# A change to a kernel

A Trainium2 kernel in raw Bass. Each change is traced through the code before it is run; then its result is given, and at the end why.

## The inputs

From the reference program:

~~~python
kernel_name = 'mk_vit_tower_d2_tok_img256_r4_e4b103'
~~~

The reference program's inputs, by name, type and shape:

~~~text
x: float32 [4, 3, 224, 224]
L0_tok_ln1_g: float32 [192]
L0_tok_ln1_b: float32 [192]
L0_tok_W1: float32 [192, 64]
L0_tok_b1: float32 [64]
L0_tok_ln2_g: float32 [64]
L0_tok_ln2_b: float32 [64]
L0_tok_Wp1: float32 [64, 64]
L0_tok_bp1: float32 [64]
L0_tok_lnp_g: float32 [64]
L0_tok_lnp_b: float32 [64]
L0_tok_Wp2: float32 [64, 64]
L0_tok_bp2: float32 [64]
L0_attn_wq: float32 [64, 64]
L0_attn_wk: float32 [64, 64]
L0_attn_wv: float32 [64, 64]
L0_attn_wa: float32 [64, 128]
L0_attn_wg: float32 [64, 64]
L0_attn_wo: float32 [64, 64]
L0_attn_gn_weight: float32 [64]
L0_attn_gn_bias: float32 [64]
L0_attn_bias: float32 [64]
L0_ffn_sW1: float32 [64, 64]
L0_ffn_sb1: float32 [64]
L0_ffn_sW2: float32 [64, 128]
L0_ffn_sb2: float32 [128]
L0_ffn_sW3: float32 [128, 64]
L0_ffn_sb3: float32 [64]
L0_ffn_eW1: float32 [4, 64, 128]
L0_ffn_eb1: float32 [4, 128]
L0_ffn_eW2: float32 [4, 128, 64]
L0_ffn_eb2: float32 [4, 64]
L0_ffn_eW3: float32 [4, 64, 64]
L0_ffn_eb3: float32 [4, 64]
L0_ffn_gW: float32 [64, 4]
L0_ffn_gb: float32 [4]
L1_attn_Q: float32 [8, 32, 64]
L1_attn_K: float32 [8, 32, 64]
L1_attn_VO: float32 [8, 64, 64]
L1_ffn_router_w: float32 [8, 64]
L1_ffn_w1: float32 [8, 64, 64]
L1_ffn_b1: float32 [8, 64]
L1_ffn_w2: float32 [8, 64, 64]
L1_ffn_b2: float32 [8, 64]
~~~

## The kernel

This version passes the check below. Parts that the changes do not touch are left out, as marked.

~~~python
from contextlib import ExitStack
import numpy as np
import concourse.bass as bass
from concourse import mybir
from concourse.alu_op_type import AluOpType as ALU
F32 = mybir.dt.float32
F32R = mybir.dt.float32r
ACT = mybir.ActivationFunctionType
AX = mybir.AxisListType
B, C, IMG, PS = 4, 3, 224, 8
NP = IMG // PS
TOK = NP * NP
HALF = TOK // 2
HCOL = NP // 2
D = 64
FEAT = C * PS * PS
KF = FEAT // 2
REP = 3
EPS = 1e-5
T = 112
NT = TOK // T
HEADS, R = 8, 32
HG = 4
NH = B * HEADS
LEAD = 12
E0, E1 = 4, 8
GT = 98
NGT = HALF // GT
HROWS = 98
GROUPS = 7
class Tally:
    def __init__(self, start=0):
        self.n, self.reg = start, 0
    def one(self):
        self.n += 1
        return 1
    def now(self):
        return self.reg + self.n
    def next(self):
        return self.reg + self.n + 1
def repeat(engine, start, stop, per, body):
    before = {t: t.n for t in per}
    with engine.Fori(start, stop) as i:
        for t, k in per.items():
            t.reg = (i - start) * k if start else i * k
        body(i)
        for t, k in per.items():
            assert t.n - before[t] == k, (t.n - before[t], k)
    for t, k in per.items():
        t.n, t.reg = before[t] + k * (stop - start), 0
TABLE_A = [("ident", 128), ("center", 128), ("mean", 128), ("w1", 2 * D), ("wp1", 128), ("wp2", 128),
# ... lines 52 to 58 left out
TABLE_B = [("ident", 128), ("center", 128), ("mean", 128), ("router", 2 * E1), ("mw1", E1 * 128),
           ("mw2", E1 * 128), ("mb2", 128), ("sel1", E1 * 128), ("idx1", E1), ("mb1", E1)]
def columns(table):
    at, out = 0, {}
    for name, n in table:
        out[name] = (at, at + n)
        at += n
    return out, at
COLS_A, WIDTH_A = columns(TABLE_A)
COLS_B, WIDTH_B = columns(TABLE_B)
def build(nc, x, table_a, table_b, out):
    ctx = ExitStack()
    with ctx:
        def sem(name):
            return ctx.enter_context(nc.semaphore(name))
        def sb(stack, name, shape, dt=F32):
            return stack.enter_context(nc.sbuf_tensor(name, shape, dt))
        wb = sb(ctx, "wb", [128, WIDTH_B])
        H = sb(ctx, "H", [128, B, HALF])
        xhat = sb(ctx, "xhat", [128, B, HALF])
        eps = sb(ctx, "eps", [128, 1])
        VB = sb(ctx, "VB", [128, HEADS, 2 * D + 2])
        XV = sb(ctx, "XV", [T, B, NT, D])
        reg1 = ExitStack()
        X = sb(reg1, "X", [T, C, PS, IMG])
# ... lines 84 to 102 left out
        QKH = sb(reg1, "QKH", [128, 2, B * 2, TOK], F32R)
        QKL = sb(reg1, "QKL", [128, 2, B * 2, TOK], F32R)
        reg2 = ExitStack()
# ... lines 106 to 108 left out
        XF = sb(reg2, "XF", [D, B, TOK])
        reg2.close()
        reg2 = ExitStack()
        Qs = sb(reg2, "Qs", [HROWS, 4, TOK], F32R)
        Ks = sb(reg2, "Ks", [HROWS, 4, TOK], F32R)
        XVs = sb(reg2, "XVs", [T, 4, NT * D])
        VBs = sb(reg2, "VBs", [128, 4, 2 * D + 2])
        PT = sb(reg2, "PT", [T, 2, TOK])
        CT = sb(reg2, "CT", [128, 4 * T])
        mx = sb(reg2, "mx", [T, NT])
        mhl = sb(reg2, "mhl", [T, 2 * NT], F32R)
        mT = sb(reg2, "mT", [2 * NT, T], F32R)
        zi = sb(reg2, "zi", [T, NT])
        part = sb(reg2, "part", [T, NT * D])
        OUT = sb(reg2, "OUT", [T, 2 * B, NT * D])
        reg2.close()
        reg1.close()
        reg1 = ExitStack()
        g1 = sb(reg1, "g1", [128, 2, E1, HALF])
        wT1 = sb(reg1, "wT1", [96, 2, HALF], F32R)
        sel1r = sb(reg1, "sel1r", [96, E1, 128], F32R)
        gate1 = Gate(lambda n, shape, dt=F32: sb(reg1, n, shape, dt), E1)
        sqm = sb(reg1, "sqm", [128, B, HALF])
        rsm = sb(reg1, "rsm", [128, B, HALF])
        OT = sb(reg1, "OT", [T, 2, 4, 128])
        reg1.close()
        row_store = [nc.dram_tensor(f"row_store{n}", (2, TOK), F32, kind="Internal").ap() for n in range(4)]
        P = ctx.enter_context(nc.psum_tensor("P", [128, 8, 512], F32))
        def bank(n, w=HALF):
            return P[:, n, 0:w]
        def A(name, rows=128):
            lo, hi = COLS_A[name]
            return wa[0:rows, lo:hi]
        def Bt(name, rows=128):
            lo, hi = COLS_B[name]
            return wb[0:rows, lo:hi]
        def col(name, n=0, rows=128):
            lo = COLS_A[name][0] + n
            return wa[0:rows, lo:lo + 1]
        def square_buf(S):
            return sqm if S == 5 else sq
        def rstd_buf(S):
            return rsm if S == 5 else rs
# ... lines 152 to 154 left out
        vec_step, act_step = sem("vec_step"), sem("act_step")
# ... lines 156 to 163 left out
        logits_full, expo_in, expo_out, gates_ready = (sem("logits_full"), sem("expo_in"), sem("expo_out"),
                                                       sem("gates_ready"))
        hid_full, hid_done = sem("hid_full"), sem("hid_done")
        wbc_full, wbc_done, moe_full = sem("wbc_full"), sem("wbc_done"), sem("moe_full")
        qk_full, qk_hi, qk_lo = sem("qk_full"), sem("qk_hi"), sem("qk_lo")
        xv_full, xv_done, slots_set = sem("xv_full"), sem("xv_done"), sem("slots_set")
        slot_in = [sem(f"slot_in{s}") for s in range(4)]
        mrow_in = [sem(f"mrow_in{s}") for s in range(4)]
        rows_out = sem("rows_out")
        max_full, max_done, mhl_ready = sem("max_full"), sem("max_done"), sem("mhl_ready")
        st_full, exp_done, av_done, ctx_done = sem("st_full"), sem("exp_done"), sem("av_done"), sem("ctx_done")
        proj_full, proj_done = sem("proj_full"), sem("proj_done")
        sums, join_full = sem("sums"), sem("join_full")
        out_full, out_copied, stored = sem("out_full"), sem("out_copied"), [sem(f"stored{b}") for b in range(B)]
        block = ctx.enter_context(nc.Block())
        H_AFTER = {GATE: 0, MOE0: B, ATT: 2 * B, MOE1: 3 * B}
        def hid_index():
            index, n = {}, 0
            for b in range(B + 1):
                if b >= 1:
# ... lines 184 to 210 left out
        def _(sync):
            for b in range(B):
                sync.dma_start(X[NP * b:NP * (b + 1), :, :, :].rearrange("i c p w -> i c (p w)"),
                               x[b].rearrange("c (i p) w -> i c (p w)", p=PS)).then_inc(pixels_in, 16)
            sync.dma_start(wb[:, :], table_b).then_inc(wb_in, 16)
            for b in range(B):
                sync.wait_ge(normed, 4 * ATT + b + 1)
                for h in range(2):
                    sync.dma_start(XF[:, b, h * HALF:(h + 1) * HALF],
                                   xhat[h * D:(h + 1) * D, b, :]).then_inc(xf_in[b], 16)
            sync.wait_ge(slots_set, 1)
            def fill(i, b, group, s):
                rows = slice(s * R, (s + 1) * R)
                for dst, src in ((Qs[0:R, s, :], QKH[rows, 0, i, :]), (Qs[R:2 * R, s, :], QKH[rows, 0, i, :]),
                                 (Qs[2 * R:3 * R, s, :], QKL[rows, 0, i, :]),
                                 (Ks[0:R, s, :], QKH[rows, 1, i, :]), (Ks[R:2 * R, s, :], QKL[rows, 1, i, :]),
                                 (Ks[2 * R:3 * R, s, :], QKH[rows, 1, i, :])):
                    sync.dma_start(dst.bitcast(F32), src.bitcast(F32)).then_inc(slot_in[s], 16)
                sync.dma_start(XVs[:, s, :], XV[:, b, :, :].rearrange("p t d -> p (t d)")).then_inc(slot_in[s], 16)
                sync.dma_start(VBs[:, s, :], VB[:, group * 4 + s, :]).then_inc(slot_in[s], 16)
            def max_rows(i, s):
                sync.wait_ge(max_done, 8 * (4 * i + s) + 8)
                n = 4 * i + s
                sync.dma_start(row_store[s].rearrange("r (t c) -> (r t) c", c=T), mT[:, :].bitcast(F32)).then_inc(rows_out, 16)
                sync.wait_ge(rows_out, 16 * n + 16)
                sync.dma_start(Qs[96:98, s, :].bitcast(F32), row_store[s]).then_inc(mrow_in[s], 16)
            for s in range(4):
                fill(0, 0, 0, s)
            max_rows(0, 0)
            def heads(i, b, group):
                for s in range(4):
                    max_rows(i + (s == 3), (s + 1) % 4)
                    sync.wait_ge(proj_full, 4 * i + s + 1)
                    fill(i + 1, b, group, s)
            def image(b):
                heads(2 * b, b, 1)
                heads(2 * b + 1, b + 1, 0)
            repeat(sync, 0, B - 1, {}, image)
            heads(2 * B - 2, B - 1, 1)
            for s in range(1, 4):
                max_rows(2 * B - 1, s)
            rows = out.rearrange("b (k i j) d -> b k i j d", k=REP, i=NP)
            for b in range(B):
                sync.wait_ge(out_copied, 2 * (b + 1))
                for k in range(REP):
                    for h in range(2):
                        for jj in range(4):
                            nct = 4 if jj < 2 else 3
                            dst = rows[b, k, :, :, :][:, h * HCOL + jj:h * HCOL + min(jj + 4 * (nct - 1) + 1, HCOL):4, :]
                            sync.dma_start(dst, OT[jj * NP:(jj + 1) * NP, b % 2, 0:nct, h * D:(h + 1) * D]).then_inc(stored[b], 16)
            for b in range(B):
                sync.wait_ge(stored[b], 16 * REP * 8)
        @block.scalar
        def _(scalar):
            scalar.dma_start(wa[:, :], table_a).then_inc(wa_in, 16)
            steps = Tally()
            def deviations(g, p):
                scalar.wait_ge(stats_ready, g + 1)
                nc.scalar.activation(sd[:, p, :], mv[:, p, :, 1], ACT.Sqrt, bias=eps[0:T, :]).then_inc(sd_ready, 1)
            def turned_patches(g, p):
                scalar.wait_ge(turned, g + 1)
                for k in range(2):
                    nc.scalar.activation(xT[:, p, k, :], P[0:KF, 2 * p + k, 0:4 * T], ACT.Identity,
                                         bias=col("ln1_b", k, KF), scale=col("ln1_g", k, KF)).then_inc(xT_ready, 1)
            def tokens_out(g, p):
                scalar.wait_ge(patch_full, g + 1)
                nc.scalar.activation(
                    state.rearrange("p b (j i) -> p b j i", i=NP)[:, :, bass.ds(2 * g, 2), :].rearrange("p b j i -> p j b i"),
                    P[:, 4 + p, 0:2 * T].rearrange("p (j b i) -> p j b i", j=2, b=B), ACT.Identity,
                    bias=col("b1")).then_inc(t0_done, 1)
# ... lines 281 to 285 left out
            def cycle(g, p):
                deviations(g + 1, 1 - p)
                turned_patches(g, p)
                tokens_out(g - 1, 1 - p)
            def two(i):
                cycle(2 * i + 1, 1)
                cycle(2 * i + 2, 0)
# ... lines 293 to 297 left out
            def norm(S):
                for b in range(B):
                    scalar.wait_ge(centred, 4 * S + b + 1)
                    nc.scalar.activation(square_buf(S)[:, b, :], bank(b), ACT.Square).then_inc(squared, 1)
                for b in range(B):
                    scalar.wait_ge(var_full, 4 * S + b + 1)
                    nc.scalar.activation(rstd_buf(S)[:, b, :], bank(4 + b), ACT.Ln, bias=eps[:, :]).then_inc(act_step, steps.one())
                for b in range(B):
                    scalar.wait_ge(act_step, steps.now() - (B - 1 - b))
                    nc.scalar.activation(rstd_buf(S)[:, b, :], rstd_buf(S)[:, b, :], ACT.Exp, scale=-0.5).then_inc(rstd_ready, 1)
            norm(TOK2)
            for b in range(B):
                scalar.wait_ge(main_full, b + 1)
                nc.scalar.activation(state[:, b, :], bank(b), ACT.Identity, bias=col("bp1")).then_inc(t1_ready, 1)
            norm(POOL3)
            for b in range(B):
# ... lines 314 to 316 left out
            for b in range(B):
                scalar.wait_ge(main_full, B + b + 1)
                nc.scalar.activation(H[:, b, :], bank(b), ACT.Identity, bias=col("bp2")).then_inc(h0_ready, 1)
            norm(GATE)
            for b in range(B):
                scalar.wait_ge(main_full, 2 * B + b + 1)
                nc.scalar.activation(act[:, b, :], bank(b), ACT.Silu).then_inc(silu_ready, 1)
            norm(MOE0)
            def exponents(gate, n):
                src, dst = (gate.dif, gate.ex) if n == 0 else (gate.d21, gate.e21)
                nc.scalar.activation(dst, src, ACT.Exp).then_inc(expo_out, 1)
            def hidden(key, dst, func, bias=None, rows=128, width=HALF):
                k = HID[key]
                scalar.wait_ge(hid_full, k + 1)
                nc.scalar.activation(dst, P[0:rows, k % 4, 0:width], func, **({} if bias is None else dict(bias=bias)))\
                  .then_inc(hid_done, 1)
# ... lines 333 to 354 left out
            for b in range(B):
# ... lines 356 to 361 left out
                nc.scalar.activation(XV[:, b, :, 0:D - 1], P[0:T, 4 + b, 0:NT * D].rearrange("p (t d) -> p t d", d=D)[:, :, 0:D - 1],
                                     ACT.Copy).then_inc(xv_done, 1)
            scalar.wait_ge(slots_set, 1)
            def exp_tile(k, p, first):
                scalar.wait_ge(st_full, k + 1)
                if not first:
                    scalar.wait_ge(av_done, k - 1)
                nc.scalar.activation(PT[:, p, :].rearrange("p (c n) -> p c n", c=2), P[0:T, 2 + 2 * p:4 + 2 * p, 0:HALF],
                                     ACT.Exp, scale=float(D) ** -0.5).then_inc(exp_done, 1)
            def context_out(n, first):
                scalar.wait_ge(av_done, 7 * n + 7)
                if not first:
                    scalar.wait_ge(proj_full, n)
                nc.scalar.activation(CT[:, 0:3 * T], P[:, 6, 0:3 * T], ACT.Copy).then_inc(ctx_done, 1)
                nc.scalar.activation(CT[0:D, 3 * T:4 * T], P[0:D, 6, 3 * T:4 * T], ACT.Copy).then_inc(ctx_done, 1)
            def four_heads(i, first=False):
                for s in range(4):
                    for u in range(NT):
                        n, step = 4 * i + s, 7 * s + u
                        exp_tile(7 * n + u, step % 2, first and step < 2)
                        if u == 0 and not (first and s == 0):
                            context_out(n - 1, first and s == 1)
            four_heads(0, True)
            repeat(scalar, 1, 8, {}, four_heads)
            context_out(NH - 1, False)
            norm(MOE1)
            scalar.wait_ge(expo_in, 3)
            exponents(gate1, 0)
            for b in range(B + 1):
                if b >= 1:
                    hidden(("wT1", b - 1), wT1[:, (b - 1) % 2, :], ACT.Copy, rows=96)
                if b < B:
                    if b >= 2:
                        scalar.wait_ge(moe_full, B + b - 1)
                    for e in range(E1):
                        hidden(("g1", b, e), g1[:, b % 2, e, :], ACT.Gelu, Bt("mb1")[:, e:e + 1])
            for b in range(B):
                scalar.wait_ge(out_full, b + 1)
                if b >= 2:
                    scalar.wait_ge(stored[b - 2], 16 * REP * 8)
                nc.scalar.activation(OT[:, b % 2, 0:3, :], P[0:T, 4 + b % 2, 0:3 * 128].rearrange("p (c n) -> p c n", c=3),
                                     ACT.Copy).then_inc(out_copied, 1)
                nc.scalar.activation(OT[0:56, b % 2, 3, :], P[0:56, 4 + b % 2, 3 * 128:4 * 128], ACT.Copy).then_inc(out_copied, 1)
        @block.tensor
        def _(pe):
            def mm(dst, lhsT, rhs, start=True, stop=True, **more):
                return nc.tensor.matmul(dst, lhsT, rhs, start=start, stop=stop, **more)
            pe.wait_ge(wa_in, 16)
            for h in range(2):
                last = mm(P[h * D:(h + 1) * D, 7, 0:HEADS * D], A("fold", D), A("vo", D))
            last.then_inc(vo_full, 1)
            def turn(g, p):
                pe.wait_ge(xn_ready, g + 1)
                for q in range(4):
                    for k in range(2):
                        last = nc.tensor.transpose(P[0:KF, 2 * p + k, q * T:(q + 1) * T], xn[:, p, q, k * KF:(k + 1) * KF],
                                                   A("ident", T)[:, 0:T])
                last.then_inc(turned, 1)
            def project(g, p):
                pe.wait_ge(xT_ready, 2 * g + 2)
                w1 = A("w1", KF).rearrange("p (k d) -> p k d", k=2)
                for k in range(2):
                    for h in range(2):
                        last = mm(P[h * D:(h + 1) * D, 4 + p, 0:2 * T], w1[:, k, :], xT[:, p, k, 2 * T * h:2 * T * (h + 1)],
                                  k == 0, k == 1)
                last.then_inc(patch_full, 1)
            turn(0, 0)
            def two(i):
                turn(2 * i + 1, 1)
                project(2 * i, 0)
                turn(2 * i + 2, 0)
                project(2 * i + 1, 1)
            repeat(pe, 0, 3, {}, two)
            project(6, 0)
            def norm(S, src, source, count):
                for b in range(B):
                    pe.wait_ge(source, count(b))
                    mm(bank(b), Bt("center"), src[:, b, :]).then_inc(centred, 1)
                for b in range(B):
                    pe.wait_ge(squared, 4 * S + b + 1)
                    mm(bank(4 + b), Bt("mean"), square_buf(S)[:, b, :]).then_inc(var_full, 1)
            pe.wait_ge(wb_in, 16)
            pe.wait_ge(vb_ready, 1)
            norm(TOK2, state, t0_done, lambda b: GROUPS)
            for b in range(B):
                pe.wait_ge(normed, 4 * TOK2 + b + 1)
                mm(bank(b), A("wp1"), xhat[:, b, :]).then_inc(main_full, 1)
            norm(POOL3, state, t1_ready, lambda b: b + 1)
            for b in range(B):
                pe.wait_ge(silu_ready, b + 1)
                mm(bank(b), A("wp2"), act[:, b, :]).then_inc(main_full, 1)
            norm(GATE, H, h0_ready, lambda b: b + 1)
            for b in range(B):
                pe.wait_ge(normed, 4 * GATE + b + 1)
                mm(bank(b), A("wg"), xhat[:, b, :]).then_inc(main_full, 1)
            pe.wait_ge(woy_ready, 1)
            for b in range(B):
                pe.wait_ge(silu_ready, B + b + 1)
                mm(bank(4 + b), woy[:, :], act[:, b, :]).then_inc(main_full, 1)
            norm(MOE0, H, h_ready, lambda b: b + 1)
            def logits(weights, E, S):
                pe.wait_ge(normed, 4 * S + B)
                for b in range(B):
                    for ct in range(NGT):
                        at = (b * NGT + ct) * 2 * E
                        last = mm(P[0:GT, 4, at:at + 2 * E], xhat[:, b, ct * GT:(ct + 1) * GT], weights)
                last.then_inc(logits_full, 1)
            def bank_of(key, first):
                k = HID[key]
                if k - 4 >= first:
                    pe.wait_ge(hid_done, k - 3)
                return k % 4
            def gate_rows(key, wsp, b, first):
                n = bank_of(key, first)
                for ct in range(NGT):
                    last = nc.tensor.transpose(P[0:96, n, ct * GT:(ct + 1) * GT], wsp[:, b * NGT + ct, :].bitcast(F32),
                                               Bt("ident", GT)[:, 0:GT])
                last.then_inc(hid_full, 1)
# ... lines 480 to 483 left out
            def first_layer(b):
                for e in range(E0):
                    for h in range(2):
                        mm(bank(bank_of(("l1", b, e, h), 0)), ew1[:, e, h, :], xhat[:, b, :]).then_inc(hid_full, 1)
                mm(bank(bank_of(("s1", b), 0)), A("sw1"), xhat[:, b, :]).then_inc(hid_full, 1)
            def broadcast_gate(sel, rows, n):
                if n >= 2:
                    pe.wait_ge(wbc_done, n - 1)
                mm(bank(5 + n % 2), sel, rows).then_inc(wbc_full, 1)
            logits(A("gw"), E0, MOE0)
            first_layer(0)
            for b in range(B):
# ... lines 496 to 502 left out
                for h in range(2):
                    mm(bank(bank_of(("s2", b, h), 0)), sw2[:, h, :], s1[:, :]).then_inc(hid_full, 1)
                if b == 0:
                    pe.wait_ge(gates_ready, 1)
# ... lines 507 to 527 left out
            for b in range(B):
                pe.wait_ge(normed, 4 * ATT + b + 1)
                for k in range(8):
                    if 8 * b + k >= 4:
                        pe.wait_ge(qk_lo, 8 * b + k - 3)
                    elif b == 0:
                        pe.wait_ge(normed, 4 * ATT + B)
                    mm(bank(k % 4), qk[:, k // 4, k // 2 % 2, k % 2, :], xhat[:, b, :]).then_inc(qk_full, 1)
                pe.wait_ge(xf_in[b], 32)
                for t in range(NT):
                    last = nc.tensor.transpose(P[0:T, 4 + b, t * D:(t + 1) * D], XF[:, b, t * T:(t + 1) * T],
                                               A("ident", D)[:, 0:D])
                last.then_inc(xv_full, 1)
            pe.wait_ge(xv_done, B)
            pe.wait_ge(qk_lo, 8 * B)
            def max_tile(i, s, t, first):
                if t == 0:
                    pe.wait_ge(slot_in[s], 128 * (i + 1))
                if not first:
                    pe.wait_ge(max_done, 8 * (4 * i + s) + t)
                for c in range(2):
                    last = mm(P[0:T, c, 0:HALF], Qs[0:96, s, t * T:(t + 1) * T], Ks[0:96, s, c * HALF:(c + 1) * HALF])
                last.then_inc(max_full, 1)
            def max_turn(i, s):
                pe.wait_ge(mhl_ready, 4 * i + s + 1)
                pe.wait_ge(max_done, 8 * (4 * i + s) + 7)
                nc.tensor.transpose(P[0:2 * NT, 0, 0:T], mhl[:, :].bitcast(F32), Bt("ident", T)[:, 0:T]).then_inc(max_full, 1)
            def score_tile(i, s, u, p, first):
                k = 7 * (4 * i + s) + u
                if u == 0:
                    pe.wait_ge(mrow_in[s], 16 * (i + 1))
                if not first:
                    pe.wait_ge(exp_done, k - 1)
                for c in range(2):
                    last = mm(P[0:T, 2 + 2 * p + c, 0:HALF], Ks[:, s, u * T:(u + 1) * T], Qs[:, s, c * HALF:(c + 1) * HALF])
                last.then_inc(st_full, 1)
            def context_tile(i, s, u, p, first):
                n = 4 * i + s
                if u == 0:
                    if not first:
                        pe.wait_ge(ctx_done, 2 * n)
                pe.wait_ge(exp_done, 7 * n + u + 1)
                tiles = PT[:, p, :].rearrange("p (t c) -> p t c", c=T)
                xv = XVs[:, s, u * D:(u + 1) * D]
                mm(P[0:D, 6, 0:4 * T], xv, tiles[:, 0:7:2, :], u == 0, u == NT - 1)
                mm(P[D:128, 6, 0:3 * T], xv, tiles[:, 1:6:2, :], u == 0, u == NT - 1).then_inc(av_done, 1)
            def head_out(i, s, first):
                n = 4 * i + s
                pe.wait_ge(ctx_done, 2 * n + 2)
                if not first:
                    pe.wait_ge(proj_done, n)
                for k in range(4):
                    w = 2 * D + 2 if k < 3 else D + 1
                    last = mm(P[0:T, 7, k * 130:k * 130 + w], CT[:, k * T:(k + 1) * T], VBs[:, s, 0:w])
                last.then_inc(proj_full, 1)
            def four_heads(i, first=False, final=False):
                for s in range(4):
                    for u in range(NT):
                        step = 7 * s + u
                        score_tile(i, s, u, step % 2, first and step < 2)
                        if not (first and step == 0):
                            before = step - 1
                            context_tile(i if before >= 0 else i - 1, before // 7 % 4, before % 7, before % 2,
                                         first and before < 7)
                        if u == 2:
                            if not (first and s == 0):
                                head_out(i if s else i - 1, (s - 1) % 4, first and s == 1)
                            if not (final and s == 3):
                                max_turn(i + (s == 3), (s + 1) % 4)
                        ahead = step + LEAD
                        if not (final and ahead >= 28):
                            max_tile(i + ahead // 28, ahead // 7 % 4, ahead % 7, False)
            for j in range(LEAD):
                if j == 7:
                    max_turn(0, 0)
                max_tile(0, j // 7, j % 7, j == 0)
            four_heads(0, first=True)
            repeat(pe, 1, 7, {}, four_heads)
            four_heads(7, final=True)
            context_tile(7, 3, 6, 1, False)
            head_out(7, 3, False)
            pe.wait_ge(sums, 3 * 2 * B)
            ident = Bt("ident", T)
            for b in range(B):
                for t in range(NT):
                    lo, hi = t * T, (t + 1) * T
                    pieces = []
# ... lines 615 to 627 left out
            def hidden_layer(b):
                for e in range(E1):
                    mm(bank(bank_of(("g1", b, e), HID1)), mw1[:, e, :], xhat[:, b, :]).then_inc(hid_full, 1)
            hidden_layer(0)
            for b in range(B):
# ... lines 633 to 664 left out
        def _(vector):
            steps = Tally()
            def own():
                vector.wait_ge(vec_step, steps.now())
            nc.vector.memset(eps[:, :], EPS).then_inc(eps_set, 1)
            nc.vector.memset(VB[:, :, :], 0.0).then_inc(vec_step, steps.one())
            nc.vector.memset(XV[:, :, :, :], 1.0)
            def pixels(g, q):
                return X.rearrange("p c r w -> p (c r) w")[:, :, bass.ds((q // 2 * HCOL + 2 * g + q % 2) * PS, PS)]
            def stats(g, p):
                for q in range(4):
                    nc.vector.bn_stats(bst[:, p, q, :], pixels(g, q)).then_inc(vec_step, steps.one())
            def moments(g, p):
                for q in range(4):
                    last = nc.vector.bn_aggr(mv[:, p, q, :], bst[:, p, q, :])
                last.then_inc(stats_ready, 1)
            def apply(g, p):
                vector.wait_ge(sd_ready, g + 1)
                nc.vector.reciprocal(ri[:, p, :], sd[:, p, :]).then_inc(vec_step, steps.one())
                own()
                for q in range(4):
                    last = nc.vector.tensor_scalar(xn[:, p, q, :].rearrange("p (r w) -> p r w", w=PS), pixels(g, q),
                                                   mv[:, p, q, 0:1], ri[:, p, q:q + 1], ALU.subtract, ALU.mult)
                last.then_inc(xn_ready, 1)
# ... lines 689 to 695 left out
            def cycle(g, p):
                stats(g + 1, 1 - p)
                apply(g, p)
                moments(g + 1, 1 - p)
            def two(i):
                cycle(2 * i + 1, 1)
                cycle(2 * i + 2, 0)
# ... lines 703 to 711 left out
            last.then_inc(vb_ready, 1)
            nc.vector.tensor_scalar(ycol[:, :], col("gn_w"), 0.0, col("gn_b"), ALU.mult, ALU.add).then_inc(vec_step, steps.one())
            own()
            nc.vector.tensor_scalar(woy[:, :], A("wo"), ycol[:, :], None, ALU.mult).then_inc(woy_ready, 1)
            nc.vector.tensor_copy(sel0r[:, :, :], A("sel0", 96).rearrange("p (e n) -> p e n", e=E0)).then_inc(sel0_ready, 1)
            def norm(S):
                for b in range(B):
                    vector.wait_ge(rstd_ready, 4 * S + b + 1)
                    ins = nc.vector.tensor_tensor(xhat[:, b, :], bank(b), rstd_buf(S)[:, b, :], ALU.mult)
                    if S == TOK2:
                        ins.then_inc(vec_step, steps.one())
                        own()
                        ins = nc.vector.tensor_scalar(xhat[:, b, :], xhat[:, b, :], col("ln2_g"), col("ln2_b"), ALU.mult, ALU.add)
                    ins.then_inc(normed, 1)
# ... lines 726 to 733 left out
            def tt(o, a, b_, op):
                nc.vector.tensor_tensor(o, a, b_, op).then_inc(vec_step, steps.one())
                own()
            def reduce(o, a, op):
                nc.vector.tensor_reduce(o, a, AX.X, op).then_inc(vec_step, steps.one())
                own()
            def gating(gate, E, bias, idx, pair_softmax, asked):
                N = B * NGT * 2
                wide = [GT, N, E]
                def over(r):
                    return r.unsqueeze(2).broadcast_to(wide)
# ... lines 745 to 752 left out
                reduce(gate.m[:, :], gate.ex, ALU.add)
                nc.vector.reciprocal(gate.m[:, :], gate.m[:, :]).then_inc(vec_step, steps.one())
                own()
                tt(gate.p[:, :, :], gate.ex, over(gate.m[:, :]), ALU.mult)
# ... lines 757 to 759 left out
                for r, s in zip(best, chosen):
# ... lines 761 to 765 left out
                    if r is best[0]:
                        nc.vector.scalar_tensor_tensor(gate.a[:, :, :], s, -2.0, probs, ALU.mult, ALU.add)\
                          .then_inc(vec_step, steps.one())
                        own()
                        probs = gate.a[:, :, :]
                if pair_softmax:
                    nc.vector.tensor_tensor(gate.d21, gate.v2[:, :], gate.v1[:, :], ALU.subtract).then_inc(expo_in, 1)
                    vector.wait_ge(expo_out, asked["exp"] + 1)
                    nc.vector.tensor_scalar(gate.m[:, :], gate.e21, 1.0, None, ALU.add).then_inc(vec_step, steps.one())
                    own()
                    nc.vector.reciprocal(gate.v1[:, :], gate.m[:, :]).then_inc(vec_step, steps.one())
                    own()
                    tt(gate.v2[:, :], gate.e21, gate.v1[:, :], ALU.mult)
                else:
                    tt(gate.m[:, :], gate.v1[:, :], gate.v2[:, :], ALU.add)
                    nc.vector.tensor_scalar(gate.m[:, :], gate.m[:, :], 1e-12, None, ALU.max).then_inc(vec_step, steps.one())
                    own()
                    nc.vector.reciprocal(gate.m[:, :], gate.m[:, :]).then_inc(vec_step, steps.one())
                    own()
                    tt(gate.v1[:, :], gate.v1[:, :], gate.m[:, :], ALU.mult)
# ... lines 786 to 790 left out
                hi, lo = gate.wsp[:, :, 0:2 * E], gate.wsp[:, :, 32:32 + 2 * E]
                nc.vector.tensor_copy(hi, w).then_inc(vec_step, steps.one())
                own()
                nc.vector.tensor_tensor(lo, w, hi.bitcast(F32), ALU.subtract).then_inc(gates_ready, 1)
            nc.vector.memset(gate0.wsp[:, :, :].bitcast(F32), 0.0).then_inc(vec_step, steps.one())
            own()
            gating(gate0, E0, A("gb", GT)[:, 0:E0], A("idx0", GT), True, {"logits": 1, "exp": 1})
            def times_gate(n, buf):
                vector.wait_ge(wbc_full, n + 1)
                nc.vector.tensor_tensor(buf, bank(5 + n % 2), buf, ALU.mult).then_inc(wbc_done, 1)
            for b in range(B):
                for e in range(E0):
                    times_gate(E0 * b + e, h2[:, e, :])
                vector.wait_ge(moe_full, b + 1)
                nc.vector.scalar_tensor_tensor(H[:, b, :], bank(7), col("sb3"), H[:, b, :], ALU.add, ALU.add)\
                  .then_inc(h_ready, 1)
            norm(ATT)
            for n in range(8 * B):
                b, k = n // 8, n % 8
                cols = (slice(None), k // 4, 2 * b + k // 2 % 2, slice(k % 2 * HALF, (k % 2 + 1) * HALF))
                vector.wait_ge(qk_hi, n + 1)
                nc.vector.tensor_tensor(QKL[cols], bank(k % 4), QKH[cols].bitcast(F32), ALU.subtract).then_inc(qk_lo, 1)
            vector.wait_ge(xv_done, B)
            nc.vector.memset(Ks[96:98, :, :].bitcast(F32), 1.0)
            nc.vector.memset(CT[D:128, 3 * T:4 * T], 0.0).then_inc(vec_step, steps.one())
            own()
            nc.vector.memset(CT[0:D, 3 * T:4 * T], 0.0).then_inc(slots_set, 1)
            def row_max(i, s, t):
                vector.wait_ge(max_full, 8 * (4 * i + s) + t + 1)
                nc.vector.tensor_reduce(mx[:, t:t + 1], P[0:T, 0:2, 0:HALF], AX.XY, ALU.max).then_inc(max_done, 1)
            def minus_max(i, s):
                vector.wait_ge(max_done, 8 * (4 * i + s) + 7)
                nc.vector.tensor_scalar(mhl[:, 0:NT], mx[:, :], -1.0, None, ALU.mult).then_inc(vec_step, steps.one())
                own()
                nc.vector.scalar_tensor_tensor(mhl[:, NT:2 * NT], mx[:, :], -1.0, mhl[:, 0:NT].bitcast(F32),
                                               ALU.mult, ALU.subtract).then_inc(mhl_ready, 1)
            def max_rows(i, s):
                vector.wait_ge(max_full, 8 * (4 * i + s) + 8)
                nc.vector.tensor_copy(mT[:, :], P[0:2 * NT, 0, 0:T]).then_inc(max_done, 1)
            def divide(i, s):
                vector.wait_ge(proj_full, 4 * i + s + 1)
                got = P[0:T, 7, 0:NT * (D + 1)].rearrange("p (t d) -> p t d", d=D + 1)
                nc.vector.reciprocal(zi[:, :], got[:, :, D]).then_inc(vec_step, steps.one())
                own()
                over = zi[:, :].unsqueeze(2).broadcast_to([T, NT, D])
                dst = OUT[:, i, :] if s == 0 else part[:, :]
                nc.vector.tensor_tensor(dst.rearrange("p (t d) -> p t d", d=D), got[:, :, 0:D], over, ALU.mult)\
                  .then_inc(proj_done, 1)
                vector.wait_ge(proj_done, 4 * i + s + 1)
                if s:
                    nc.vector.tensor_tensor(OUT[:, i, :], OUT[:, i, :], part[:, :], ALU.add).then_inc(sums, 1)
                    vector.wait_ge(sums, 3 * i + s)
            def four_heads(i, first=False, final=False):
                for s in range(4):
                    for u in range(NT):
                        ahead = 7 * s + u + LEAD
                        if u == 3 and not (first and s == 0):
                            divide(i if s else i - 1, (s - 1) % 4)
                        if u == 2 and not (final and s == 3):
                            max_rows(i + (s == 3), (s + 1) % 4)
                        if not (final and ahead >= 28):
                            row_max(i + ahead // 28, ahead // 7 % 4, ahead % 7)
                            if u == 1:
                                minus_max(i + ahead // 28, ahead // 7 % 4)
            for j in range(LEAD):
                if j == 7:
                    minus_max(0, 0)
                    max_rows(0, 0)
                row_max(0, j // 7, j % 7)
            four_heads(0, first=True)
            repeat(vector, 1, 7, {steps: 4 * 2}, four_heads)
            four_heads(7, final=True)
            divide(7, 3)
            for b in range(B):
                vector.wait_ge(join_full, b + 1)
                nc.vector.tensor_tensor(H[:, b, :], bank(b), H[:, b, :], ALU.add).then_inc(h_ready, 1)
            nc.vector.tensor_copy(sel1r[:, :, :], Bt("sel1", 96).rearrange("p (e n) -> p e n", e=E1)).then_inc(sel1_ready, 1)
            nc.vector.memset(gate1.wsp[:, :, :].bitcast(F32), 0.0).then_inc(vec_step, steps.one())
            own()
            norm(MOE1)
            gating(gate1, E1, None, Bt("idx1", GT), False, {"logits": 2, "exp": 3})
            for b in range(B):
# ... lines 873 to 875 left out
                tt(xhat[:, b, :], bank(7), xhat[:, b, :], ALU.add)
                nc.vector.tensor_tensor(H[:, b, :], xhat[:, b, :], H[:, b, :], ALU.add).then_inc(h_ready, 1)
class Gate:
    def __init__(self, tile, E):
        N = B * NGT * 2
        wide = {n: tile(f"gate{E}_{n}", [GT, N, E]) for n in ("a", "dif", "ex", "p", "s1", "s2")}
        flat = {n: tile(f"gate{E}_{n}", [GT, N]) for n in ("m", "v1", "v2", "d21", "e21")}
        self.a, self.p, self.s1, self.s2 = wide["a"], wide["p"], wide["s1"], wide["s2"]
        self.dif, self.ex = wide["dif"][:, :, :], wide["ex"][:, :, :]
        self.m, self.v1, self.v2 = flat["m"], flat["v1"], flat["v2"]
        self.d21, self.e21 = flat["d21"][:, :], flat["e21"][:, :]
        self.wsp = tile(f"gate{E}_wsp", [GT, B * NGT, 96], F32R)
def kernel(**inputs):
# ... lines 889 to 895 left out
    def table(cols, width, blocks):
        t = np.zeros((128, width), np.float32)
        for name, value in blocks.items():
            lo, hi = cols[name]
            t[0:value.shape[0], lo:hi] = value.reshape(value.shape[0], hi - lo)
        return t
    def diag(w):
        m = np.zeros((128, 2 * w.shape[1]), np.float32)
        m[0:D, 0:w.shape[1]] = w
        m[D:128, w.shape[1]:] = w
        return m
    def side(w):
        m = np.zeros((128, 2, w.shape[1]), np.float32)
        m[0:D, 0] = w
        m[D:128, 1] = w
        return m
    def twice(v):
        return np.concatenate([v, v]).reshape(128, 1)
    def features(v):
        v = v.reshape(PS * PS, C, -1).transpose(1, 0, 2).reshape(2, KF, -1)
        return v.transpose(1, 0, 2)
    def selectors(E):
        m = np.zeros((96, E, 128), np.float32)
        for e in range(E):
            for h in range(2):
                m[h * E + e, e, h * D:(h + 1) * D] = 1
                m[32 + h * E + e, e, h * D:(h + 1) * D] = 1
        return m
    def gate_biases(v):
        E = v.shape[0]
        m = np.zeros((96, 128), np.float32)
        for h in range(2):
            for r in (0, 32):
                m[r + h * E:r + (h + 1) * E, h * D:(h + 1) * D] = v
        return m
# ... lines 931 to 940 left out
    table_a = table(COLS_A, WIDTH_A, common | {
# ... lines 942 to 946 left out
        "sel0": selectors(E0), "gb": np.tile(moe0["gb"], (128, 2)),
        "idx0": np.tile(np.arange(E0, 0, -1, dtype=np.float32), (128, 1)),
# ... lines 949 to 955 left out
    table_b = table(COLS_B, WIDTH_B, common | {
        "router": diag(moe1["router_w"].T), "mw1": np.stack([diag(moe1["w1"][e]) for e in range(E1)], 1),
        "mw2": np.stack([diag(moe1["w2"][e]) for e in range(E1)], 1), "mb2": gate_biases(moe1["b2"]),
        "sel1": selectors(E1), "idx1": np.tile(np.arange(E1, 0, -1, dtype=np.float32), (128, 1)),
# ... lines 960 to 962 left out
    aps = [nc.dram_tensor(n, v.shape, F32, kind="ExternalInput").ap() for n, v in arrays.items()]
    result = nc.dram_tensor("out", (B, REP * TOK, D), F32, kind="ExternalOutput").ap()
# ... lines 965 to 968 left out
~~~

## The check

Each version is built for the chip and then run in the instruction-level simulator with its race detector on. The run must end, and the outputs must be finite and agree with the reference within bounds. A version can fail by a data race, a semaphore race, a deadlock, NaN or inf, wrong values, a read of memory that it has not written, or a refusal by the build. The simulator fills memory that was never written with NaN and refuses most reads of bytes that still belong to an earlier tile. The race detector takes semaphore waits and drains, with what follows from them, as order. Queue order serves between TensorE's matmuls and transposes, except in the row-tile case below; on another engine it does not order a compute instruction's write after an earlier compute instruction's read, whatever the distance. It also counts as data races, when nothing orders them, two engines on one PSUM bank and 32-partition quadrant, reads included; two matmuls from different row tiles of one tiling mode into one bank and quadrant; and two Pool instructions in which different Q7 cores both read or both write the same 16 partitions, the cores being counted from each operand's start partition. A wait on an engine's compute instruction covers its earlier compute instructions. Most reads of SBUF or PSUM bytes last written under another tensor's name are refused, padding included.

## Change 1, to the kernel above

~~~diff
--- before.py
+++ after.py
@@ -22,6 +22,7 @@
 HEADS, R = 8, 32
 HG = 4
 NH = B * HEADS
+TURN = 3
 LEAD = 12
 E0, E1 = 4, 8
 GT = 98
@@ -115,11 +116,12 @@
         VBs = sb(reg2, "VBs", [128, 4, 2 * D + 2])
         PT = sb(reg2, "PT", [T, 2, TOK])
         CT = sb(reg2, "CT", [128, 4 * T])
-        mx = sb(reg2, "mx", [T, NT])
+        mx = sb(reg2, "mx", [T, 2, NT])
+        mxf = sb(reg2, "mxf", [T, NT])
         mhl = sb(reg2, "mhl", [T, 2 * NT], F32R)
         mT = sb(reg2, "mT", [2 * NT, T], F32R)
         zi = sb(reg2, "zi", [T, NT])
-        part = sb(reg2, "part", [T, NT * D])
+        part = sb(reg2, "part", [T, 2, NT * D])
         OUT = sb(reg2, "OUT", [T, 2 * B, NT * D])
         reg2.close()
         reg1.close()
@@ -171,6 +173,7 @@
         mrow_in = [sem(f"mrow_in{s}") for s in range(4)]
         rows_out = sem("rows_out")
         max_full, max_done, mhl_ready = sem("max_full"), sem("max_done"), sem("mhl_ready")
+        turn_full, turn_done = sem("turn_full"), sem("turn_done")
         st_full, exp_done, av_done, ctx_done = sem("st_full"), sem("exp_done"), sem("av_done"), sem("ctx_done")
         proj_full, proj_done = sem("proj_full"), sem("proj_done")
         sums, join_full = sem("sums"), sem("join_full")
@@ -229,7 +232,7 @@
                 sync.dma_start(XVs[:, s, :], XV[:, b, :, :].rearrange("p t d -> p (t d)")).then_inc(slot_in[s], 16)
                 sync.dma_start(VBs[:, s, :], VB[:, group * 4 + s, :]).then_inc(slot_in[s], 16)
             def max_rows(i, s):
-                sync.wait_ge(max_done, 8 * (4 * i + s) + 8)
+                sync.wait_ge(turn_done, 4 * i + s + 1)
                 n = 4 * i + s
                 sync.dma_start(row_store[s].rearrange("r (t c) -> (r t) c", c=T), mT[:, :].bitcast(F32)).then_inc(rows_out, 16)
                 sync.wait_ge(rows_out, 16 * n + 16)
@@ -372,8 +375,7 @@
                 scalar.wait_ge(av_done, 7 * n + 7)
                 if not first:
                     scalar.wait_ge(proj_full, n)
-                nc.scalar.activation(CT[:, 0:3 * T], P[:, 6, 0:3 * T], ACT.Copy).then_inc(ctx_done, 1)
-                nc.scalar.activation(CT[0:D, 3 * T:4 * T], P[0:D, 6, 3 * T:4 * T], ACT.Copy).then_inc(ctx_done, 1)
+                nc.scalar.activation(CT[:, :], P[:, 6, 0:4 * T], ACT.Copy).then_inc(ctx_done, 1)
             def four_heads(i, first=False):
                 for s in range(4):
                     for u in range(NT):
@@ -402,6 +404,16 @@
                 nc.scalar.activation(OT[:, b % 2, 0:3, :], P[0:T, 4 + b % 2, 0:3 * 128].rearrange("p (c n) -> p c n", c=3),
                                      ACT.Copy).then_inc(out_copied, 1)
                 nc.scalar.activation(OT[0:56, b % 2, 3, :], P[0:56, 4 + b % 2, 3 * 128:4 * 128], ACT.Copy).then_inc(out_copied, 1)
+        @block.gpsimd
+        def _(pool):
+            def heads(i, first=False):
+                for s in range(1, 4):
+                    pool.wait_ge(proj_done, 4 * i + s + 1)
+                    if not (first and s == 1):
+                        pool.wait_ge(sums, 3 * i + s - 1)
+                    nc.gpsimd.tensor_tensor(OUT[:, i, :], OUT[:, i, :], part[:, s % 2, :], ALU.add).then_inc(sums, 1)
+            heads(0, True)
+            repeat(pool, 1, 2 * B, {}, heads)
         @block.tensor
         def _(pe):
             def mm(dst, lhsT, rhs, start=True, stop=True, **more):
@@ -540,18 +552,15 @@
                 last.then_inc(xv_full, 1)
             pe.wait_ge(xv_done, B)
             pe.wait_ge(qk_lo, 8 * B)
-            def max_tile(i, s, t, first):
-                if t == 0:
+            def max_tile(i, s, t, c, first=False):
+                if t == 0 and c == 0:
                     pe.wait_ge(slot_in[s], 128 * (i + 1))
                 if not first:
-                    pe.wait_ge(max_done, 8 * (4 * i + s) + t)
-                for c in range(2):
-                    last = mm(P[0:T, c, 0:HALF], Qs[0:96, s, t * T:(t + 1) * T], Ks[0:96, s, c * HALF:(c + 1) * HALF])
-                last.then_inc(max_full, 1)
+                    pe.wait_ge(max_done, 14 * (4 * i + s) + 2 * t + c - 1)
+                mm(P[0:T, c, 0:HALF], Qs[0:96, s, t * T:(t + 1) * T], Ks[0:96, s, c * HALF:(c + 1) * HALF]).then_inc(max_full, 1)
             def max_turn(i, s):
                 pe.wait_ge(mhl_ready, 4 * i + s + 1)
-                pe.wait_ge(max_done, 8 * (4 * i + s) + 7)
-                nc.tensor.transpose(P[0:2 * NT, 0, 0:T], mhl[:, :].bitcast(F32), Bt("ident", T)[:, 0:T]).then_inc(max_full, 1)
+                nc.tensor.transpose(P[0:2 * NT, 0, 0:T], mhl[:, :].bitcast(F32), Bt("ident", T)[:, 0:T]).then_inc(turn_full, 1)
             def score_tile(i, s, u, p, first):
                 k = 7 * (4 * i + s) + u
                 if u == 0:
@@ -565,7 +574,7 @@
                 n = 4 * i + s
                 if u == 0:
                     if not first:
-                        pe.wait_ge(ctx_done, 2 * n)
+                        pe.wait_ge(ctx_done, n)
                 pe.wait_ge(exp_done, 7 * n + u + 1)
                 tiles = PT[:, p, :].rearrange("p (t c) -> p t c", c=T)
                 xv = XVs[:, s, u * D:(u + 1) * D]
@@ -573,7 +582,7 @@
                 mm(P[D:128, 6, 0:3 * T], xv, tiles[:, 1:6:2, :], u == 0, u == NT - 1).then_inc(av_done, 1)
             def head_out(i, s, first):
                 n = 4 * i + s
-                pe.wait_ge(ctx_done, 2 * n + 2)
+                pe.wait_ge(ctx_done, n + 1)
                 if not first:
                     pe.wait_ge(proj_done, n)
                 for k in range(4):
@@ -584,23 +593,31 @@
                 for s in range(4):
                     for u in range(NT):
                         step = 7 * s + u
+                        ahead = step + LEAD
+                        more = not (final and ahead >= 28)
+                        tile = (i + ahead // 28, ahead // 7 % 4, ahead % 7)
                         score_tile(i, s, u, step % 2, first and step < 2)
+                        if u == TURN and not (final and s == 3):
+                            pe.wait_ge(max_done, 14 * (4 * i + s + 1) + 14 + 4 * (not (final and s == 2)) - 1)
+                            max_turn(i + (s == 3), (s + 1) % 4)
+                            pe.wait_ge(turn_done, 4 * i + s + 2)
+                        if more:
+                            max_tile(*tile, 0)
                         if not (first and step == 0):
                             before = step - 1
                             context_tile(i if before >= 0 else i - 1, before // 7 % 4, before % 7, before % 2,
                                          first and before < 7)
-                        if u == 2:
-                            if not (first and s == 0):
-                                head_out(i if s else i - 1, (s - 1) % 4, first and s == 1)
-                            if not (final and s == 3):
-                                max_turn(i + (s == 3), (s + 1) % 4)
-                        ahead = step + LEAD
-                        if not (final and ahead >= 28):
-                            max_tile(i + ahead // 28, ahead // 7 % 4, ahead % 7, False)
+                        if u == 2 and not (first and s == 0):
+                            head_out(i if s else i - 1, (s - 1) % 4, first and s == 1)
+                        if more:
+                            max_tile(*tile, 1)
             for j in range(LEAD):
-                if j == 7:
+                if j == 9:
+                    pe.wait_ge(max_done, 2 * 9 - 1)
                     max_turn(0, 0)
-                max_tile(0, j // 7, j % 7, j == 0)
+                    pe.wait_ge(turn_done, 1)
+                for c in range(2):
+                    max_tile(0, j // 7, j % 7, c, j == 0)
             four_heads(0, first=True)
             repeat(pe, 1, 7, {}, four_heads)
             four_heads(7, final=True)
@@ -811,54 +828,61 @@
                 vector.wait_ge(qk_hi, n + 1)
                 nc.vector.tensor_tensor(QKL[cols], bank(k % 4), QKH[cols].bitcast(F32), ALU.subtract).then_inc(qk_lo, 1)
             vector.wait_ge(xv_done, B)
-            nc.vector.memset(Ks[96:98, :, :].bitcast(F32), 1.0)
-            nc.vector.memset(CT[D:128, 3 * T:4 * T], 0.0).then_inc(vec_step, steps.one())
-            own()
-            nc.vector.memset(CT[0:D, 3 * T:4 * T], 0.0).then_inc(slots_set, 1)
-            def row_max(i, s, t):
-                vector.wait_ge(max_full, 8 * (4 * i + s) + t + 1)
-                nc.vector.tensor_reduce(mx[:, t:t + 1], P[0:T, 0:2, 0:HALF], AX.XY, ALU.max).then_inc(max_done, 1)
+            nc.vector.memset(P[D:128, 6, 3 * T:4 * T], 0.0)
+            nc.vector.memset(Ks[96:98, :, :].bitcast(F32), 1.0).then_inc(slots_set, 1)
+            def row_max(i, s, t, c):
+                vector.wait_ge(max_full, 14 * (4 * i + s) + 2 * t + c + 1)
+                nc.vector.tensor_reduce(mx[:, c, t:t + 1], bank(c)[0:T, :], AX.X, ALU.max).then_inc(max_done, 1)
             def minus_max(i, s):
-                vector.wait_ge(max_done, 8 * (4 * i + s) + 7)
-                nc.vector.tensor_scalar(mhl[:, 0:NT], mx[:, :], -1.0, None, ALU.mult).then_inc(vec_step, steps.one())
+                vector.wait_ge(max_done, 14 * (4 * i + s) + 14)
+                nc.vector.tensor_tensor(mxf[:, :], mx[:, 0, :], mx[:, 1, :], ALU.max).then_inc(vec_step, steps.one())
                 own()
-                nc.vector.scalar_tensor_tensor(mhl[:, NT:2 * NT], mx[:, :], -1.0, mhl[:, 0:NT].bitcast(F32),
+                nc.vector.tensor_scalar(mhl[:, 0:NT], mxf[:, :], -1.0, None, ALU.mult).then_inc(vec_step, steps.one())
+                own()
+                nc.vector.scalar_tensor_tensor(mhl[:, NT:2 * NT], mxf[:, :], -1.0, mhl[:, 0:NT].bitcast(F32),
                                                ALU.mult, ALU.subtract).then_inc(mhl_ready, 1)
             def max_rows(i, s):
-                vector.wait_ge(max_full, 8 * (4 * i + s) + 8)
-                nc.vector.tensor_copy(mT[:, :], P[0:2 * NT, 0, 0:T]).then_inc(max_done, 1)
+                vector.wait_ge(turn_full, 4 * i + s + 1)
+                nc.vector.tensor_copy(mT[:, :], P[0:2 * NT, 0, 0:T]).then_inc(turn_done, 1)
             def divide(i, s):
-                vector.wait_ge(proj_full, 4 * i + s + 1)
+                n = 4 * i + s
+                vector.wait_ge(proj_full, n + 1)
                 got = P[0:T, 7, 0:NT * (D + 1)].rearrange("p (t d) -> p t d", d=D + 1)
                 nc.vector.reciprocal(zi[:, :], got[:, :, D]).then_inc(vec_step, steps.one())
                 own()
                 over = zi[:, :].unsqueeze(2).broadcast_to([T, NT, D])
-                dst = OUT[:, i, :] if s == 0 else part[:, :]
+                dst = OUT[:, i, :] if s == 0 else part[:, s % 2, :]
+                if s == 3:
+                    vector.wait_ge(sums, 3 * i + 1)
+                elif s and not (isinstance(i, int) and i == 0):
+                    vector.wait_ge(sums, 3 * i - (s == 2))
                 nc.vector.tensor_tensor(dst.rearrange("p (t d) -> p t d", d=D), got[:, :, 0:D], over, ALU.mult)\
                   .then_inc(proj_done, 1)
-                vector.wait_ge(proj_done, 4 * i + s + 1)
-                if s:
-                    nc.vector.tensor_tensor(OUT[:, i, :], OUT[:, i, :], part[:, :], ALU.add).then_inc(sums, 1)
-                    vector.wait_ge(sums, 3 * i + s)
             def four_heads(i, first=False, final=False):
                 for s in range(4):
                     for u in range(NT):
                         ahead = 7 * s + u + LEAD
+                        more = not (final and ahead >= 28)
+                        tile = (i + ahead // 28, ahead // 7 % 4, ahead % 7)
+                        if u == TURN and not (final and s == 3):
+                            max_rows(i + (s == 3), (s + 1) % 4)
+                        if more:
+                            row_max(*tile, 0)
                         if u == 3 and not (first and s == 0):
                             divide(i if s else i - 1, (s - 1) % 4)
-                        if u == 2 and not (final and s == 3):
-                            max_rows(i + (s == 3), (s + 1) % 4)
-                        if not (final and ahead >= 28):
-                            row_max(i + ahead // 28, ahead // 7 % 4, ahead % 7)
+                        if more:
+                            row_max(*tile, 1)
                             if u == 1:
                                 minus_max(i + ahead // 28, ahead // 7 % 4)
             for j in range(LEAD):
                 if j == 7:
                     minus_max(0, 0)
+                if j == 9:
                     max_rows(0, 0)
-                row_max(0, j // 7, j % 7)
+                for c in range(2):
+                    row_max(0, j // 7, j % 7, c)
             four_heads(0, first=True)
-            repeat(vector, 1, 7, {steps: 4 * 2}, four_heads)
+            repeat(vector, 1, 7, {steps: 4 * 3}, four_heads)
             four_heads(7, final=True)
             divide(7, 3)
             for b in range(B):
~~~

### Trace

1. The diff, hunk by hunk.
- `TURN = 3` is new; `LEAD` stays 12.
- `mx` becomes [T,2,NT], `mxf` [T,NT] is new, and `part` gains a second half.
- Semaphores `turn_full` and `turn_done` are new.
- Sync `max_rows` waits on `turn_done` instead of `max_done`.
- `context_out` becomes one copy of all of bank 6 into `CT`, with one `ctx_done`.
- A gpsimd block adds `part` into `OUT` and increments `sums`.
- PE `max_tile` works per bank c (banks 0 and 1), 14 increments a head. `max_turn` uses `turn_full`.
- `ctx_done` waits go from 2n to n and from 2n+2 to n+1.
- PE `four_heads` and the prologue are reordered, with waits on `max_done` and `turn_done` around the turn.
- Vector: a memset of P bank 6 replaces the CT memsets. `row_max` runs per bank, `minus_max` has three instructions, `divide` loses its add, and the order changes.

2. Space. `mx` grows by 28 bytes, `mxf` adds 28 and `part` adds 1792. The total cannot be formed because lines 84 to 102 are left out. The growth is small.

3. Per-bank maxima. Tile op number k = 14n + 2t + c waits `max_done >= k - 1`. The earlier user of bank c is op k-2, whose completion makes the count k-1.
- k=2 (bank 0) waits 1, so op 0 has been read. k=3 (bank 1) waits 2.
- k=0 and 1 skip the wait. Banks 0 and 1 were last read for qk, and `pe.wait_ge(qk_lo, 8 * B)` covers that.
- `row_max` waits `max_full >= k + 1`.
The banks alternate, so VectorE reads one while TensorE writes the other, and the Trainium skill's bank × quadrant rule holds.

4. Prologue turn. At j=9, tiles 0 to 8 have been issued, which is 18 ops. PE waits `2 * 9 - 1` = 17. That covers op 16, the last one in bank 0. Vector ran `minus_max(0, 0)` at j=7, after 14 maxima, and reaches `max_rows(0, 0)` at j=9 with 18 done. PE transposes and raises `turn_full` to 1, vector copies and raises `turn_done` to 1, and PE goes on. After j=11, 24 ops have been issued: head 0 complete and head 1 with t=0 to 4.

5. Do `mx`, `mxf`, `mhl` and `mT` get overwritten too early?
- `mx`: the first instruction of `minus_max` is followed by `own()`, so its reads are complete before the next `row_max`.
- `mxf`: its last reader raises `mhl_ready`, PE waits for that before the turn, and vector waits `turn_full` before a later `minus_max`. The same chain covers `mhl`.
- `mT`: `score_tile` at u=0 waits `mrow_in[s]`, which follows sync's wait on `rows_out`. The next turn is issued after that, so the store has finished reading `mT`.
All four are ordered.

6. Turn in the main loop, first trip: i=0, s=0, so n=0. The line is `pe.wait_ge(max_done, 14 * (4 * i + s + 1) + 14 + 4 * (not (final and s == 2)) - 1)`. Its value is 14 + 14 + 4 - 1 = 31. It stands before `max_tile(*tile, 0)` of the same u. PE's issue up to it:
- u=0: ahead=12, head 1 t=5, ops 24 and 25.
- u=1: ahead=13, head 1 t=6, ops 26 and 27.
- u=2: ahead=14, head 2 t=0, ops 28 and 29.
- u=3: the wait for 31 comes first.
So 30 ops have been issued, numbered 0 to 29. Can `max_done` reach 31?

7. Who increments `max_done`? In the changed code only `row_max` does, once per op; `max_rows` now increments `turn_done`. The semaphore starts its use in this section, and the printed qk and xv code has no increment of it. Vector has consumed 30 ops after u=2. At u=3 vector first runs `max_rows(1, ...)`, which waits `turn_full >= 2`. That increment belongs to the `max_turn` that PE has not reached. Even if vector skipped it, the next `row_max` would need `max_full >= 31`, which needs op 30, and op 30 is behind PE's wait. `max_done` therefore stops at 30.

8. Is the constant off, or the count? Before a turn at u the last issued tile is that of u-1. For u=3 that is t=0 of head n+2, so the highest reachable value is 14(n+2)+2, and the last bank 0 op needs 14(n+2)+1. The line asks 14(n+2)+3. That value fits a turn at u=4, where tiles t=0 and t=1 have been issued: 4 - 1 = 3. The prologue's j=9 has two tiles of the next head before it, which also fits 2·2 - 1 = 3. With `TURN = 3` only one tile is ahead, so the figure cannot be met by any schedule. The same holds for every later n with the 4 term; only the final s=2 trip, without it, would pass.

9. Could something fail before that point?
- The memset of `P[D:128, 6, 3 * T:4 * T]` follows `vector.wait_ge(xv_done, B)`, so the bank 6 transpose and its ScalarE read are finished. Scalar waits `slots_set`, and PE's first bank 6 matmul waits `exp_done`, so it precedes both. The write is 4-byte, legal for VectorE.
- A `start` matmul on columns 0:3T clears bits and not data, as the Trainium skill's PSUM page states, so the zeros stay for the full copy into `CT`.
- The Ks memset precedes `slots_set`, for which sync waits before its fills.

10. The rest, briefly.
- `divide` lost its own `proj_done` wait; rewriting `zi` is still ordered, since `proj_full` n+1 follows PE's wait on `proj_done` n.
- `part`: s=1 waits 3i, s=2 waits 3i-1, s=3 waits 3i+1. Each is the add that last read that half.
- GpSimd touches only SBUF operands, `OUT` and `part`, which is legal, and its `sums` wait orders each add after the previous one.
- `repeat` with `{steps: 4 * 3}` matches two from `minus_max` plus one from `divide` per head.

11. Weighing. The races examined close. The first turn of the main loop asks for 31 maxima when only 30 can exist, while vector waits for that same turn. The stall is certain on every schedule, before any output. The forecast is a deadlock at head 0, u=3.

Verdict before the run: it deadlocks (chance of passing: 2 in 100).

### Result

The version deadlocked.

~~~text
DeadlockException: Deadlock detected!
simulate(): machine quiescent with 18 timeline(s) still parked — deadlock:
  core 0 I-1033: parked on SemWait { wait: SyncWait { sync_type: semaphore, id: 161, ant_name: Some("st_full"), wait_mode: sem_ge_imm, wait_value: Some(5), wait_reg: None }, receive_overhead_ns: 4 }
  core 0 I-118: parked on SemWait { wait: SyncWait { sync_type: semaphore, id: 160, ant_name: Some("turn_done"), wait_mode: sem_ge_reg, wait_value: None, wait_reg: Some("SP_tmp_115") }, receive_overhead_ns: 0 }
  core 0 I-1421: parked on SemWait { wait: SyncWait { sync_type: semaphore, id: 166, ant_name: Some("proj_done"), wait_mode: sem_ge_imm, wait_value: Some(2), wait_reg: None }, receive_overhead_ns: 35 }
  core 0 I-2106: parked on SemWait { wait: SyncWait { sync_type: semaphore, id: 157, ant_name: Some("max_done"), wait_mode: sem_ge_imm, wait_value: Some(31), wait_reg: None }, receive_overhead_ns: 12 }
  core 0 I-4094: parked on SemWait { wait: SyncWait { sync_type: semaphore, id: 159, ant_name: Some("turn_full"), wait_mode: sem_ge_imm, wait_value: Some(2), wait_reg: None }, receive_overhead_ns: 7 }
[cut]
~~~

## Trying a fix

Steps 6 to 8 found this: I-2106 is TensorE asking `max_done` for 31 while I-4094, VectorE, asks `turn_full` for 2. Only 30 maxima precede that turn. The repair derives the count from `TURN` and `LEAD`, giving 29; the prologue's 17 already fits its place.

~~~diff
--- before.py
+++ after.py
@@ -599,5 +599,5 @@
                         score_tile(i, s, u, step % 2, first and step < 2)
                         if u == TURN and not (final and s == 3):
-                            pe.wait_ge(max_done, 14 * (4 * i + s + 1) + 14 + 4 * (not (final and s == 2)) - 1)
+                            pe.wait_ge(max_done, 14 * (4 * i + s + 1) + 14 + 2 * (TURN + LEAD - 14) * (not (final and s == 2)) - 1)
                             max_turn(i + (s == 3), (s + 1) % 4)
                             pe.wait_ge(turn_done, 4 * i + s + 2)
~~~

The wait becomes 14(n+2)+1, exactly the completion of the last bank 0 maximum before the transpose, and 30 maxima are available at the first turn. In the last trip at s=2 the extra term stays zero, where 447 of 448 suffices. The remaining risk is what the stall hid: the single copy of bank 6 reading the memset zeros after start matmuls, and the GpSimd adds. Their waits recount correctly. Chance of passing: 88 in 100.

The patched version passed the check.

The pass confirms that the wait for 29 lets the pipeline run to the end with outputs within bounds; the patched version was not run on a chip. The patch cures the fault: it asks for exactly the last bank 0 maximum before the transpose, adds no order beyond that, and gives up no overlap or part of the change. The prologue's `2 * 9 - 1` stays a literal that fits `j == 9`.

## Why change 1 failed

The rule comes from the code: a wait may count only increments whose producers can run before it, so none that depends on an instruction which the waiting engine issues behind the wait. Before the change, `max_turn` waited for `8 * (4 * i + s) + 7`, which counts no further than the last maximum of its own head, whose matmuls are issued earlier. By the code a chip would stall too, since the semaphore cannot reach the value asked; the failing version was not run on one.

The trace in hindsight. Steps 6 and 7 decided it, and what they found holds: they counted the matmuls issued ahead of the wait and found VectorE held by the same turn. Step 7 misquotes one call: at that point VectorE runs `max_rows(0, 1)`, not `max_rows(1, ...)`; its wait for `turn_full` of 2 is as stated. Step 8 rightly placed the last bank 0 maximum at 14(n+2)+1, the value that the patched version asks for.

Step 2 left the space sum open because lines are left out; the run reached the simulator, so the build accepted the space. Step 7 spoke only for printed increments of `max_done`; the park bears out that no unseen one filled the gap. The failing version did not run what steps 3, 5, 9 and 10 say of the loop past its first turn; the patched version keeps those lines and passes the check.

To carry over. When a change splits a counted operation and moves a wait within a software-pipelined loop, count the increments that can arrive without anything issued behind the wait, on the first trip and on any trip that issues different work ahead of it, and compare that with the value asked.
